# A change to a kernel

A Trainium2 kernel in raw Bass. Each change is traced through the code before it is run; then its result is given, and at the end why.

## The inputs

The reference program's inputs, by name, type and shape:

~~~text
x: float32 [8, 256, 128]
ctx_768: float32 [8, 512, 96]
mask_BxS2_bf1: bool [8, 512]
g_xattn: float32 [4]
g_ffn: float32 [4]
L0_xattn_Wq: float32 [128, 128]
L0_xattn_bq: float32 [128]
L0_xattn_Wk: float32 [96, 128]
L0_xattn_bk: float32 [128]
L0_xattn_Wv: float32 [96, 128]
L0_xattn_bv: float32 [128]
L0_xattn_Wo: float32 [128, 128]
L0_xattn_bo: float32 [128]
L0_ffn_W_exp: float32 [128, 512]
L0_ffn_b_exp: float32 [512]
L0_ffn_up_weights: float32 [9, 256, 2, 2]
L0_ffn_up_bias: float32 [512]
L0_ffn_down_weights: float32 [9, 256, 2, 2]
L0_ffn_W_con: float32 [512, 128]
L0_ffn_b_con: float32 [128]
L0_ffn_down_bias: float32 [128]
L1_xattn_Wq: float32 [128, 1024]
L1_xattn_Wk: float32 [96, 1024]
L1_xattn_Wv: float32 [96, 1024]
L1_xattn_Wo: float32 [1024, 128]
L1_xattn_bo: float32 [128]
L1_xattn_q_down: float32 [128, 32]
L1_xattn_q_up: float32 [32, 1024]
L1_xattn_q_alpha: float32 [1]
L1_xattn_k_down: float32 [96, 32]
L1_xattn_k_up: float32 [32, 1024]
L1_xattn_k_alpha: float32 [1]
L1_xattn_v_down: float32 [96, 32]
L1_xattn_v_up: float32 [32, 1024]
L1_xattn_v_alpha: float32 [1]
L1_xattn_o_down: float32 [1024, 32]
L1_xattn_o_up: float32 [32, 128]
L1_xattn_o_alpha: float32 [1]
L1_xattn_Wk_ipa: float32 [96, 1024]
L1_xattn_Wv_ipa: float32 [96, 1024]
L1_ffn_w_router: float32 [128, 8]
L1_ffn_w_up: float32 [7, 128, 512]
L1_ffn_w_gate: float32 [7, 128, 512]
L1_ffn_w_down: float32 [7, 512, 128]
L1_ffn_ws_up: float32 [128, 512]
L1_ffn_ws_gate: float32 [128, 512]
L1_ffn_ws_down: float32 [512, 128]
L2_xattn_Wq: float32 [128, 1024]
L2_xattn_Wk: float32 [96, 1024]
L2_xattn_Wv: float32 [96, 1024]
L2_xattn_Wo: float32 [1024, 128]
L2_xattn_bo: float32 [128]
L2_ffn_col_emb: float32 [16, 128]
L2_ffn_gate_w1: float32 [128, 64]
L2_ffn_gate_b1: float32 [64]
L2_ffn_gate_w2: float32 [64, 16]
L2_ffn_gate_b2: float32 [16]
L2_ffn_W_cols: float32 [16, 128, 32]
L2_ffn_b_cols: float32 [16, 32]
L2_ffn_proj_w: float32 [512, 128]
L2_ffn_proj_b: float32 [128]
L2_ffn_ln_g: float32 [128]
L2_ffn_ln_b: float32 [128]
L3_xattn_Wq: float32 [128, 128]
L3_xattn_Wk: float32 [96, 128]
L3_xattn_Wv: float32 [96, 128]
L3_xattn_Wo: float32 [128, 128]
L3_ffn_Wr: float32 [128, 8]
L3_ffn_br: float32 [8]
L3_ffn_W_up: float32 [4, 128, 341]
L3_ffn_b_up: float32 [4, 341]
L3_ffn_W_down: float32 [8, 341, 128]
L3_ffn_b_down: float32 [8, 128]
~~~

## The kernel

This version passes the check below. Parts that the changes do not touch are left out, as marked.

~~~python
from contextlib import ExitStack
import numpy as np
import concourse.bass as bass
from concourse import mybir
ALU = mybir.AluOpType
ACT = mybir.ActivationFunctionType
AXX = mybir.AxisListType.X
F32 = mybir.dt.float32
F16 = mybir.dt.float16
BF16 = mybir.dt.bfloat16
U8 = mybir.dt.uint8
U32 = mybir.dt.uint32
I32 = mybir.dt.int32
P = 128
B, SQ, D = 8, 256, 128
SK, DC = 512, 96
QT = SQ // P
KC = SK // P
NT = B * QT
HEADS = 16
# ... lines 21 to 24 left out
IPA = 4
RANK = 32
HIDE_ROW, HIDE_KEY = 30000.0, -30000.0
W_SCALE = 64.0
# ... lines 29 to 31 left out
def alloc(nc, ctx, name):
    def sb(n, shape, dt=F32):
        return ctx.enter_context(nc.sbuf_tensor(f"{name}_{n}", shape, dt))
    def ps(n, shape, dt=F32):
        return ctx.enter_context(nc.psum_tensor(f"{name}_{n}", shape, dt))
    def sem(n):
        SEMAPHORES.append(nc.alloc_semaphore(f"{name}_{n}"))
        return SEMAPHORES[-1]
    return sb, ps, sem
# ... lines 41 to 44 left out
    return ap[b] if isinstance(b, int) else ap[bass.ds(b, 1)].rearrange("a p n -> (a p) n")
LEAD = 10
# ... lines 47 to 52 stand in the diff
        self.opening_fill, self.lead_fill, self.step_fill = opening_fill, lead_fill, step_fill
        self.name, self.clip, self.bias, self.mask, self.out_bias, self.gate = name, clip, bias, mask, out_bias, gate
        self.dh = D // HEADS
        self.scale = self.dh ** -0.5
        self.shift_k = MASK_K if mask else 1.0
        self.turns = {}
        for key in self.bank_order():
# ... lines 60 to 66 stand in the diff
            out += {0: [("XT", b + 2)], 3: [("Q", b + 2)], 12: [("K", b + 2)], 14: [("V", b + 2)]}.get(h, [])
        if 1 <= b <= B:
# ... lines 69 to 75 stand in the diff
        out = self.opening()
        for n in self.steps():
            out += self.bank_uses(n)
        return out
    def filled(self, n):
# ... lines 81 to 101 stand in the diff
        kst = [sb(f"kst{i}", [P, NG, SK], F16) for i in range(3)]
        qst = [sb(f"qst{i}", [P, NG, SQ], F16) for i in range(3)]
# ... lines 104 to 109 left out
        r_sum, r_rows = sb("r_sum", [P, 4 * HEADS]), sb("r_rows", [P, QT, 2, P])
        row_ps = [ps(f"row_ps{i}", [P, QT, SK]) for i in range(2)]
# ... lines 112 to 120 stand in the diff
        rows_ready, max_ready = sem("rows_ready"), sem("max_ready")
        parts_step, parts_ready = sem("parts_step"), sem("parts_ready")
# ... lines 123 to 135 left out
        loads = [(wk[0:DC, :], dram["Wk"]), (wv[0:DC, :], dram["Wv"])]
# ... lines 137 to 140 left out
        if sh.out_bias:
            loads.append((bo[:, :], dram["bo"].unsqueeze(0)))
        @block.sync
        def _(sp):
            def load_ctx(p):
# ... lines 146 to 152 stand in the diff
                    sp.wait_ge(k_stacked, 16 * p)
                for s, part in enumerate((k_hi, k_lo, k_hi)):
                    sp.dma_start(rows[s], part[:, :]).then_inc(k_written, 16)
# ... lines 156 to 188 stand in the diff
                if p >= 1:
                    full(pool, ("XT", p - 1))
                for t in range(QT):
                    at = p * QT + t
                    ins = pool.tensor_scalar(xn[:, t, :], x_res[:, at, :], mv[:, at, 0:1], rstd[:, at:at + 1],
                                             ALU.subtract, ALU.mult)
                ins.then_inc(xn_ready, 1)
            def split_max(k):
                raw, kept, out = neg_max[k % 4][:, :, :], kept_max[:, :, :], shift_parts[k % 2]
                first, second = (out[:, :, :, 25 + i].rearrange("p t h -> p h t") for i in range(2))
# ... lines 199 to 207 left out
                else:
                    pool.tensor_scalar(first, raw, 1.0 / sh.shift_k, None, ALU.mult)
                    pool.tensor_scalar(kept, raw, 1.0 / sh.shift_k, None, ALU.mult).then_inc(parts_step, 1)
# ... lines 211 to 216 stand in the diff
            pool.wait_ge(zeroed, 1)
            for v in vst:
                sums = v[:, :, :, 2 * sh.dh:2 * sh.dh + 2].rearrange("p c (s i j) w -> p (c s) i j w", s=2, i=2)
                for i in range(2):
# ... lines 221 to 229 stand in the diff
                    split_max((n + 5) // HG)
                if h == 12 and 2 <= b + 3 < B:
                    normalise(b + 3)
# ... lines 233 to 237 left out
                if folding and n >= HEADS:
                    for _ in range(1 if n % 3 == 0 else 2):
# ... lines 240 to 242 left out
                        elif rows_done < folding.row_ops:
                            folding.row_op(pool, rows_done)
                            rows_done += 1
            if folding:
# ... lines 247 to 252 stand in the diff
                if name == "XT":
                    act.copy(xnT[:, :], bank[:, 0:SQ]).then_inc(bank_free, 1)
                elif name == "Q":
                    if p:
                        act.wait_ge(q_written, 48 * p)
                    act.activation(q_hi[:, :], bank[:, 0:SQ], ACT.Identity, bias=bq[:, 0:1]).then_inc(q_hi_ready, 1)
# ... lines 259 to 262 left out
                elif name == "V":
                    if p >= 3:
                        act.wait_ge(pv_ready, NG * (p - 2))
                    dst = vst[p % 3][:, :, :, :].rearrange("p c (s i j) w -> p (c s) i j w", s=2, i=2)
# ... lines 267 to 279 stand in the diff
                b, h = divmod(n, HEADS)
# ... lines 281 to 285 left out
                if 0 <= n < STEPS:
                    if n >= PROBS:
                        act.wait_ge(pv_ready, (n - PROBS) // HG + 1)
                    for half in range(2):
                        act.wait_ge(st_ready, 2 * n + half + 1)
                        act.activation(probs[n % PROBS][:, 2 * half:2 * half + 2, :], st_ps[half][:, :, :], ACT.Exp,
                                       scale=sh.scale).then_inc(exp_ready, 1)
# ... lines 293 to 298 left out
        def _(pe):
            def use(key):
# ... lines 301 to 303 left out
                if name == "XT":
                    pe.wait_ge(xn_ready, p + 1)
# ... lines 306 to 384 left out
            def keep_busy(r, count):
                for _ in range(count):
# ... lines 387 to 396 stand in the diff
                    pe.wait_ge(max_ready, min(n + LEAD - 1, STEPS))
                keep_busy(n + LEAD, sh.lead_fill if n < HG else sh.step_fill if n < STEPS and sh.filled(n) else 0)
# ... lines 399 to 410 left out
        def _(dve):
            def take(key):
# ... lines 413 to 425 left out
                elif name == "MT":
                    u = p // NG
                    dst = qst[u % 3][:, p % NG, :]
                    dve.tensor_tensor(dst, bank[:, :].bitcast(F16)[:, 0:SQ], dst, ALU.add).then_inc(bank_free, 1)
# ... lines 430 to 437 left out
                elif name == "OP":
                    x = x_res[:, p * QT:(p + 1) * QT, :]
                    dve.scalar_tensor_tensor(x, bank[:, 0:QT * D].rearrange("p (t n) -> p t n", t=QT),
                                             gates[:, sh.gate:sh.gate + 1], x, ALU.mult, ALU.add).then_inc(bank_free, 1)
            def measure(b):
# ... lines 443 to 447 left out
                for t in range(b * QT, (b + 1) * QT):
                    dve.bn_aggr(after[1][:, t, :], after[0][:, t, :])
            if sh.bias:
# ... lines 451 to 471 stand in the diff
                    if r % HG == 0 and r >= 4 * HG:
# ... lines 473 to 486 left out
PAIRS = HEADS // 2
# ... lines 488 to 492 left out
class Wide:
    def __init__(self, name, ipa, gate):
        self.name, self.ipa, self.gate = name, ipa, gate
        self.scale = 64 ** -0.5
        self.keys = SK - IPA if ipa else SK
        self.turns, self.hi_turns = {}, {}
        for n in self.steps():
            for key in self.uses(n):
                self.turns[key] = len(self.turns)
                if key[0] in ("K", "Q", "XT"):
                    self.hi_turns[key] = len(self.hi_turns)
# ... lines 504 to 514 left out
        b, at = divmod(n, PAIRS)
# ... lines 516 to 521 left out
        if at in (3, 4) and b == B:
# ... lines 523 to 526 left out
def wide_attention(nc, sh, dram, res, const, ready):
    x_res, gates, after = res
    ident, identh, ones, eps = const
    ipa = sh.ipa
    with ExitStack() as ctx:
        sb, ps, sem = alloc(nc, ctx, sh.name)
        wo, gated_bo, tails, sel_sum, sel_r = ready.wo, ready.bo, ready.tails, ready.sel_sum, ready.sel_r
# ... lines 534 to 538 left out
        ctxb = [sb(f"ctxb{i}", [P, SK]) for i in range(2)]
        ctx_hi, ctx_lo = ([sb(f"ctx_{part}{i}", [P, SK], F16) for i in range(2)] for part in ("hi", "lo"))
        mv = ready.mv
        lnv, rstd = sb("lnv", [P, NT]), sb("rstd", [P, NT])
# ... lines 543 to 568 left out
        preset, g_written, g_loaded = sem("preset"), sem("g_written"), sem("g_loaded")
        ctx_loaded, ctx_step, ctx_ready = [sem(f"ctx_loaded{i}") for i in range(2)], sem("ctx_step"), sem("ctx_ready")
        rstd_ready, xn_ready = sem("rstd_ready"), sem("xn_ready")
# ... lines 572 to 593 left out
            def load_ctx(b):
                if b >= 2:
                    sp.wait_ge(ctx_ready, b - 1)
                sp.dma_start(ctxb[b % 2][0:DC, :], dram["ctxT"][b]).then_inc(ctx_loaded[b % 2], 16)
# ... lines 598 to 948 left out
            def normalise(b, t):
                if b and t == 0:
                    full(dve, ("XT", b - 1))
                at = b * QT + t
                ins = dve.tensor_scalar(xn[:, t, :], x_res[:, at, :], mv[:, at, 0:1], rstd[:, at:at + 1],
                                        ALU.subtract, ALU.mult)
                if t == QT - 1:
                    ins.then_inc(xn_ready, 1)
# ... lines 957 to 1039 left out
def layernorm_all(nc, name, x_res, xn, xnT, const, mv, loads, later=()):
    ident, _, _, _, _, eps = const
    with ExitStack() as ctx:
        sb, ps, sem = alloc(nc, ctx, name + "n")
        lnv, rstd = sb("lnv", [P, NT]), sb("rstd", [P, NT])
        turned = [ps(f"turned{i}", [P, 4, P]) for i in range(2)]
        loaded = sem("loaded")
        rstd_ready = sem("rstd_ready")
        xn_ready = sem("xn_ready")
# ... lines 1049 to 1090 left out
    def __init__(self, nc, ctx, name, w):
        sb, _, sem = alloc(nc, ctx, name)
        hidden, stages = self.hidden, self.stages
        self.w = w
        self.w_exp, self.w_conT, self.b_exp = sb("w_exp", [P, hidden]), sb("w_conT", [P, hidden]), sb("b_exp", [1, hidden])
        self.up_bias, self.rows = sb("up_bias", [1, hidden]), sb("rows", [P, 2, D])
        self.up, self.down = sb("up", [P, stages, 1024]), sb("down", [P, stages, 1024])
        self.t = sb("t", [P, 4, hidden // 2])
        self.t_row = sb("t_row", [1, 4, hidden // 2])
        self.loaded = sem("loaded")
        self.matrix_step, self.row_step = sem("matrix_step"), sem("row_step")
    def load(self, act):
        w = self.w
        loads = [(self.w_exp[:, :], w["W_exp"]), (self.w_conT[:, :], w["W_conT"]), (self.b_exp[:, :], w["b_exp"].unsqueeze(0)),
                 (self.up_bias[:, :], w["up_bias"].unsqueeze(0)), (self.rows[:, 0, :], w["b_con"].partition_broadcast(P)),
                 (self.rows[:, 1, :], w["down_bias"].partition_broadcast(P))]
        for dst, src in ((self.up, w["up_weights"]), (self.down, w["down_weights"])):
            for n in range(self.stages):
                loads.append((dst[:, n, :], src[n].rearrange("k o i -> (k o i)").partition_broadcast(P)))
        for dst, src in loads:
# ... lines 1111 to 1114 left out
        wv = w.rearrange("p (b s o i) -> p b s o i", s=n, o=2, i=2)
        first, second = divmod(which, 2)
# ... lines 1117 to 1127 left out
        ins = eng.tensor_tensor(v[:, :, second, :], part[2 * second], part[2 * second + 1], ALU.add)
# ... lines 1129 to 1131 left out
        k, which = divmod(k, 6)
# ... lines 1133 to 1141 left out
        n, which = divmod(k, 6)
# ... lines 1143 to 1146 left out
    def __init__(self, nc, ctx, name, dram, ipa):
        def sb(n, shape, dt=F32):
            return ctx.enter_context(nc.sbuf_tensor(f"{name}_{n}", shape, dt, side="right"))
        _, _, sem = alloc(nc, ctx, name)
        inner = HEADS * 64
        self.wo, self.bo = sb("wo", [P, PAIRS, D]), sb("bo", [P, D])
        self.wq_pair, self.wk_pair, self.wv_pair = ([sb(f"{n}_{part}", [P, inner], F16) for part in ("hi", "lo")]
                                                    for n in ("wq", "wk", "wv"))
        self.tails = [sb(f"tail{m}", [P, SK], F16) for m in range(2)]
        self.low_rows = sb("low_rows", [P, 1])
        self.sel_sum, self.sel_r = sb("sel_sum", [P, 4, 32]), sb("sel_r", [P, PAIRS, P], F16)
        self.stats, self.mv = sb("stats", [P, NT, 6]), sb("mv", [P, NT, 2])
        if ipa:
            self.ki, self.vi = sb("ki", [P, PAIRS, B * IPA]), sb("vi", [P, PAIRS, B * IPA])
            self.sel_w = sb("sel_w", [P, B, HEADS * IPA])
            self.g_all = sb("g_all", [B * IPA, HEADS, D])
        self.wq, self.wk, self.wv = (sb(n, [P, inner]) for n in ("wq", "wk", "wv"))
        self.loaded, self.split_hi, self.split_lo = sem("loaded"), sem("split_hi"), sem("split_lo")
        self.splits = ((self.wk_pair, self.wk, DC), (self.wq_pair, self.wq, P), (self.wv_pair, self.wv, DC))
        self.loads = [(self.wk[0:DC, :], dram["Wk"]), (self.wq[:, :], dram["Wq"]), (self.wv[0:DC, :], dram["Wv"]),
                      (self.wo[:, :, :], dram["Wo"].rearrange("(i p) n -> p i n", p=P)),
                      (self.tails[0][:, :], dram["tail"][0]), (self.tails[1][:, :], dram["tail"][1]),
                      (self.low_rows[:, :], dram["low_rows"]), (self.sel_sum[:, :, :], dram["sel_sum"]),
                      (self.sel_r[:, :, :], dram["sel_r"]), (self.bo[:, :], dram["bo"].partition_broadcast(P))]
# ... lines 1171 to 1179 left out
    def __init__(self, nc, ctx, name, dram, ready, ident):
        def sb(n, shape, dt=F32):
            return ctx.enter_context(nc.sbuf_tensor(f"{name}_{n}", shape, dt, side="right"))
        _, ps, sem = alloc(nc, ctx, name)
        inner = HEADS * 64
        self.ready, self.ident = ready, ident
        self.wki, self.wvi, self.wide = sb("wki", [P, inner]), sb("wvi", [P, inner]), sb("wide", [P, inner])
        self.wqT = sb("wqT", [P, PAIRS, D])
        self.small, self.alpha = sb("small", [P, D]), sb("alpha", [P, 4])
        self.ctx_ipa = sb("ctx_ipa", [P, B, IPA])
        self.ps = [ps(f"ps{i}", [P, 512]) for i in range(4)]
        self.rows = {n: slice(RANK * i, RANK * (i + 1)) for i, n in enumerate("qkvo")}
        self.first, self.second, self.scaled = sem("first"), sem("second"), sem("scaled")
        self.product, self.merged, self.setup_pe, self.setup_sb = (
            sem(n) for n in ("product", "merged", "setup_pe", "setup_sb"))
        self.first_loads, self.second_loads = ready.loads[0:2], ready.loads[2:]
        for n in "kqvo":
            loads = [(self.wide[self.rows[n], :], dram["o_downT" if n == "o" else f"{n}_up"]),
                     (self.small[self.rows[n], 0:D if n in "qo" else DC], dram["o_up" if n == "o" else f"{n}_downT"])]
            if n in "kq":
                self.first_loads = self.first_loads + loads
            else:
                self.second_loads = self.second_loads + loads
        self.first_loads = self.first_loads + [(self.alpha[:, i:i + 1], dram[f"{n}_alpha"].partition_broadcast(P))
                                               for i, n in enumerate("qkvo")]
        self.second_loads = self.second_loads + [
            (self.wki[0:DC, :], dram["Wk_ipa"]), (self.wvi[0:DC, :], dram["Wv_ipa"]),
            (self.ctx_ipa[0:DC, :, :], dram["ctxT"].rearrange("b c n -> c b n")[:, :, SK - IPA:SK])]
    def issue(self, sp):
        for dst, src in self.first_loads:
            sp.dma_start(dst, src).then_inc(self.first, 16)
        for dst, src in self.second_loads:
            sp.dma_start(dst, src).then_inc(self.second, 16)
# ... lines 1213 to 1217 left out
        at = 2 * (k % 2)
# ... lines 1219 to 1250 left out
        at = 0 if second else 2
# ... lines 1252 to 1265 left out
        at = 2 * (k % 2)
# ... lines 1267 to 1292 left out
        at = 0 if second else 2
# ... lines 1294 to 1297 left out
    ident, _, _, _, ones, eps = const
    chunks, hidden = NT // 4, 512
    with ExitStack() as ctx:
        sb, ps, sem = alloc(nc, ctx, name)
        merge = Merge(nc, ctx, name + "w", ahead_dram, ahead, ident)
        stats, mv, lnv, rstd = sb("stats", [P, NT, 6]), sb("mv", [P, NT, 2]), sb("lnv", [P, NT]), sb("rstd", [P, NT])
        xn, x_hi, x_lo = sb("xn", [P, NT, D]), sb("x_hi", [P, NT * P], F16), sb("x_lo", [P, NT * P], F16)
        w_hi, w_lo = sb("w_hi", [P, hidden], F16), sb("w_lo", [P, hidden], F16)
        w_con, bias = sb("w_con", [P, 4, D]), sb("bias", [P, 4])
# ... lines 1307 to 1311 left out
        stats_ready, rstd_ready, xn_ready = sem("stats_ready"), sem("rstd_ready"), sem("xn_ready")
        turned, hi_ready, lo_ready = sem("turned"), sem("hi_ready"), sem("lo_ready")
        w_step, w_ready, row_step, shifted = sem("w_step"), sem("w_ready"), sem("row_step"), sem("shifted")
        up_ready, hid_ready, y_ready, y_taken = sem("up_ready"), sem("hid_ready"), sem("y_ready"), sem("y_taken")
# ... lines 1316 to 1336 left out
                def keep_busy(count):
                    for _ in range(count):
                        pe.matmul(up_ps[0][:, :], dense[:, 0:P], dense[:, :], start=True, stop=True)
# ... lines 1340 to 1438 left out
                def normalise(k):
                    for t in range(4 * k, 4 * k + 4):
                        ins = dve.tensor_scalar(xn[:, t, :], x_res[:, t, :], mv[:, t, 0:1], rstd[:, t:t + 1], ALU.subtract, ALU.mult)
                    ins.then_inc(xn_ready, 1)
# ... lines 1443 to 1495 left out
    def __init__(self):
        shared = [("shared", t) for t in range(NT)]
        self.jobs = shared[:AHEAD] + [("routed", i) for i in range(TILES)] + shared[AHEAD:]
        self.step_of = {job: s for s, job in enumerate(self.jobs)}
# ... lines 1500 to 1503 left out
def expert_ffn(nc, name, x_res, gates, const, io, coming, w):
    ident, ones = const[0], const[4]
    hidden = 512
    sh = Routed()
    jobs, steps = sh.jobs, len(sh.jobs)
    with ExitStack() as ctx:
        sb, ps, sem = alloc(nc, ctx, name)
# ... lines 1511 to 1515 left out
        wr, iota, before = sb("wr", [P, 8]), sb("iota", [P, 8]), sb("before", [P, P])
# ... lines 1517 to 1527 left out
        with ExitStack() as c2:
# ... lines 1529 to 1557 left out
            with nc.Block() as block:
# ... lines 1559 to 1664 left out
                    def split(n):
                        act.activation(wg_hi[:, n, :], wg[:, n, :], ACT.Copy, scale=W_SCALE)
                        act.activation(wu_hi[:, n, :], wu[:, n, :], ACT.Copy, scale=W_SCALE).then_inc(w_hi_ready, 1)
# ... lines 1668 to 1699 left out
                def _(dve):
                    def over_experts(a):
                        return a[:, :].unsqueeze(2).broadcast_to([P, NT, 8])
                    def split(n, k):
                        dve.wait_ge(w_hi_ready, k)
                        for src, hi, lo in ((wg, wg_hi, wg_lo), (wu, wu_hi, wu_lo)):
                            ins = dve.scalar_tensor_tensor(lo[:, n, :], src[:, n, :], W_SCALE, hi[:, n, :], ALU.mult, ALU.subtract)
                        ins.then_inc(w_ready, 1)
# ... lines 1708 to 1786 left out
                    for s in range(steps + 2):
                        if 2 <= s < steps:
                            hidden_values(s)
                        ahead = sh.routed_at(s + 2)
                        if ahead is not None:
                            dve.wait_ge(xt_hi_ready, ahead + 1)
# ... lines 1793 to 1804 left out
                    for k in range(4):
                        dve.wait_ge(got[k], 16 * 4)
                        for t in range(4 * k, 4 * k + 4):
                            dve.scalar_tensor_tensor(x_res[:, t, :], yg[:, t, :], w_tok[:, t:t + 1], x_res[:, t, :],
                                                     ALU.mult, ALU.add).then_inc(summed, 1)
                        for t in range(4 * k, 4 * k + 4):
                            dve.wait_ge(summed, t + 1)
                            ins = dve.bn_stats(coming.stats[:, t, :], x_res[:, t, :])
                        ins.then_inc(next_stats, 1)
# ... lines 1814 to 1820 stand in the diff
    half = NT // 2
    with ExitStack() as ctx:
        sb, ps, sem = alloc(nc, ctx, name)
        identh = io["identh"]
        col_emb, ce2, ce_s = sb("col_emb", [cols, D]), sb("ce2", [cols, D]), sb("ce_s", [cols, D])
# ... lines 1826 to 1831 left out
        proj_w, proj_b = sb("proj_w", [P, 4, D]), sb("proj_b", [P, D])
        ln_g, ln_b, iota = sb("ln_g", [P, D]), sb("ln_b", [P, D]), sb("iota", [P, cols])
        mv, lnv, rstd = io["mv"], sb("lnv", [P, NT]), sb("rstd", [P, NT])
# ... lines 1835 to 1837 left out
        gl, th, lg, z, eq, at, d, tz, num, den = (sb(n, [P, half, cols]) for n in (
            "gl", "th", "lg", "z", "eq", "at", "d", "tz", "num", "den"))
        top, first, total, p_top = sb("top", [P, half]), sb("first", [P, half]), sb("total", [P, half]), sb("p_top", [P, NT])
# ... lines 1841 to 1844 left out
        stats2, mv2, lnv2, rstd2 = sb("stats2", [P, NT, 6]), sb("mv2", [P, NT, 2]), sb("lnv2", [P, NT]), sb("rstd2", [P, NT])
# ... lines 1846 to 1850 left out
        ce_step, ce_ready, rstd_ready, rows_ready = (
            sem(n) for n in ("ce_step", "ce_ready", "rstd_ready", "rows_ready"))
        w_step, w1_ready, w_ready = sem("w_step"), sem("w1_ready"), sem("w_ready")
        xn_ready, turned, hi_ready, lo_ready = sem("xn_ready"), sem("turned"), sem("hi_ready"), sem("lo_ready")
        hg_ready, hg_taken, routed, act_route, choice = (
            sem(n) for n in ("hg_ready", "hg_taken", "routed", "act_route", "choice"))
        masked, mask_taken, up_ready, hid_ready = sem("masked"), sem("mask_taken"), sem("up_ready"), sem("hid_ready")
# ... lines 1858 to 1863 stand in the diff
            def _(sp):
                for dst, src in ((col_emb[:, :], w["col_emb"]), (w1[:, :], w["gate_w1"]), (b1[:, :], w["gate_b1"].unsqueeze(1)),
                                 (w2[:, :], w["gate_w2"]), (b2[:, :], w["gate_b2"].partition_broadcast(P)),
                                 (iota[:, :], io["c_iota16"])):
                    sp.dma_start(dst, src).then_inc(early, 16)
                for dst, src in ((w_cols[:, :].rearrange("p (c n) -> p c n", c=cols), w["W_cols"].rearrange("c p n -> p c n")),
                                 (b_cols[:, :], w["b_colsT"]),
                                 (expand[:, :, :], io["c_expand"]),
                                 (proj_w[:, :, :], w["proj_w"].rearrange("(c p) n -> p c n", p=P)),
# ... lines 1873 to 1878 stand in the diff
                pool.tensor_scalar(w1[:, :], w1[:, :], W_SCALE, None, ALU.mult).then_inc(w1_ready, 1)
# ... lines 1880 to 1885 left out
                pool.tensor_scalar(ln_b[:, :], ln_b[:, :], gates[:, 6:7], None, ALU.mult).then_inc(gain_ready, 1)
# ... lines 1887 to 1889 left out
                for k in range(chunks):
                    four = [P, 4, D]
                    pool.wait_ge(xn_ready, k + 1)
                    pool.tensor_tensor(xb[:, 4 * k:4 * k + 4, :], xn[:, 4 * k:4 * k + 4, :],
                                       proj_b[:, :].unsqueeze(1).broadcast_to(four), ALU.add).then_inc(xb_ready, 1)
                for k in range(chunks):
                    x = x_res[:, 4 * k:4 * k + 4, :]
                    pool.tensor_tensor(x, x, ln_b[:, :].unsqueeze(1).broadcast_to(four), ALU.add).then_inc(shifted, 1)
            @block.tensor
            def _(pe):
                def turn(k):
                    pe.wait_ge(xn_ready, k + 1)
# ... lines 1902 to 1963 left out
                def keep_busy(count):
                    for _ in range(count):
                        pe.matmul(up_ps[0][:, :], dense[:, 0:P], dense[:, :], start=True, stop=True)
# ... lines 1967 to 1993 left out
                for k in range(chunks):
                    if k == 1:
                        turn_mask(1)
                    for i in range(4):
# ... lines 1998 to 2003 stand in the diff
                    act.wait_ge(turned, k + 1)
# ... lines 2005 to 2011 left out
                def gate_value(h):
                    act.wait_ge(choice, HALF_STEPS * h + 1)
                    act.activation(th[:, :, :], gl[:, :, :], ACT.Tanh, scale=0.5).then_inc(act_route, 1)
                def distance(h):
                    act.wait_ge(choice, HALF_STEPS * h + 6)
                    act.activation(tz[:, :, :], d[:, :, :], ACT.Tanh, scale=0.5).then_inc(act_route, 1)
                def take_mask(h):
                    act.wait_ge(masked, h + 1)
                    act.activation(mask_T[h][:, :], mask_ps[:, :].bitcast(F16)[0:cols, :], ACT.Copy, scale=W_SCALE).then_inc(mask_taken, 1)
                def hidden_values(k, c):
# ... lines 2022 to 2025 left out
                    act.activation(hid[k % 2][c][:, :], up_ps[n % 2][:, :], ACT.Gelu, bias=b_cols[:, c:c + 1], scale=1.0 / W_SCALE)\
                       .then_inc(hid_ready, 1)
                act.wait_ge(early, 16 * 6)
                act.activation(w1_hi[:, :], w1[:, :], ACT.Copy, scale=W_SCALE).then_inc(w_step, 1)
                act.wait_ge(ce_step, 2)
                act.activation(ce_ln[:, :], ce_n[:, :], ACT.Ln).then_inc(ce_step, 1)
# ... lines 2032 to 2038 left out
                act.activation(norm_r[:, :], ln2[:, :], ACT.Exp, scale=-0.5).then_inc(rows_ready, 1)
# ... lines 2040 to 2046 left out
                act.activation(w_hi[:, :], w_cols[:, :], ACT.Copy, scale=W_SCALE).then_inc(w_step, 1)
# ... lines 2048 to 2062 left out
                for k in range(2, chunks):
                    for c in range(4):
                        hidden_values(k, c)
                act.wait_ge(y_step, 2 * chunks)
# ... lines 2067 to 2072 stand in the diff
                    return a.unsqueeze(2).broadcast_to([P, of, cols])
                def normalise(k):
                    for t in range(4 * k, 4 * k + 4):
                        ins = dve.tensor_scalar(xn[:, t, :], x_res[:, t, :], mv[:, t, 0:1], rstd[:, t:t + 1], ALU.subtract, ALU.mult)
                    ins.then_inc(xn_ready, 1)
# ... lines 2078 to 2082 left out
                def choose(h):
                    done = HALF_STEPS * h
                    tiles = slice(half * h, half * (h + 1))
# ... lines 2086 to 2088 left out
                    dve.tensor_tensor(lg[:, :, :], route_ps[h][:, 1, :, :], over(xn_r[:, tiles]), ALU.mult).then_inc(choice, 1)
                    dve.wait_ge(choice, done + 2)
                    dve.wait_ge(act_route, 2 * h + 1)
                    dve.scalar_tensor_tensor(z[:, :, :], th[:, :, :], 0.5, lg[:, :, :], ALU.mult, ALU.add).then_inc(choice, 1)
# ... lines 2093 to 2106 left out
                def weigh(h):
                    done = HALF_STEPS * h
                    tiles = slice(half * h, half * (h + 1))
# ... lines 2110 to 2156 left out
                dve.tensor_scalar(ce_s[:, :], col_emb[:, :], ce_r[:, 0:1], None, ALU.mult).then_inc(ce_step, 1)
# ... lines 2158 to 2177 left out
                dve.wait_ge(last, 2)
                dve.wait_ge(centred, chunks)
# ... lines 2180 to 2186 stand in the diff
    chosen = NT * P // experts
    rounds, tries = 10, 7
    spans = [(0, P), (P, P), (2 * P, width - 2 * P)]
    with ExitStack() as ctx:
        sb, ps, sem = alloc(nc, ctx, name)
# ... lines 2192 to 2196 left out
        same, before, masks = sb("same", [P, P]), sb("before", [P, P]), sb("masks", [P, rounds * tries], U32)
# ... lines 2198 to 2202 left out
        loaded, wu_loaded, wd_loaded = sem("loaded"), sem("wu_loaded"), sem("wd_loaded")
        rows_stored, out_stored = sem("rows_stored"), sem("out_stored")
        loads = [(wr[:, :], w["Wr"], loaded), (br[:, :], w["br"].partition_broadcast(P), loaded), (same[:, :], io["c_same"], loaded),
# ... lines 2206 to 2208 left out
        for c, (at, n) in enumerate(spans):
# ... lines 2210 to 2337 left out
        with ExitStack() as c2:
# ... lines 2339 to 2353 left out
            with nc.Block() as block:
# ... lines 2355 to 2447 left out
                def _(act):
# ... lines 2449 to 2453 left out
                    def hidden_values(g):
                        for c, (_, n) in enumerate(spans):
# ... lines 2456 to 2459 left out
                            act.activation(mid[g % 2][c][0:n, :], up_ps[k % 2][0:n, :], ACT.Silu, bias=bu[0:n, c, g:g + 1],
                                           scale=1.0 / W_SCALE).then_inc(mid_ready, 1)
# ... lines 2462 to 2509 left out
def program(nc, io, layers):
    SEMAPHORES.clear()
    with ExitStack() as ctx:
        sb, ps, sem = alloc(nc, ctx, "top")
        x_res = sb("x_res", [P, NT, D])
        gates = sb("gates", [P, 8])
        gates_in = sb("gates_in", [P, 8])
        ident, bsel, ones = sb("ident", [P, P]), sb("bsel", [P, P]), sb("ones", [P, SK])
        identb, identh = sb("identb", [P, P], BF16), sb("identh", [P, P], F16)
        cvec, eps = sb("cvec", [P, 2]), sb("eps", [P, 1])
        mask_in, mask_f = sb("mask_in", [B, SK], U8), sb("mask_f", [B, SK])
        mask_h = sb("mask_h", [B, SK], F16)
        dense = sb("dense", [P, SK], F16)
        zeros = sb("zeros", [P, D])
        after = sb("stats", [P, NT, 6]), sb("mv", [P, NT, 2])
        loaded, ready, stored = sem("loaded"), sem("ready"), sem("stored")
        mask_rows = io["scratch_mask"]
        zeroed, slots_cleared = sem("zeroed"), sem("slots_cleared")
        io = io | {"slots_cleared": slots_cleared, "mv": after[1]}
        with nc.Block() as block:
# ... lines 2530 to 2555 left out
            def _(dve):
                dve.memset(ones[:, :], 1.0)
                dve.memset(dense[:, :], 1.0)
                dve.memset(zeros[:, :], 0.0).then_inc(zeroed, 1)
                dve.memset(eps[:, :], EPS)
                dve.wait_ge(loaded, 7 * 16)
# ... lines 2562 to 2565 left out
        const = (ident, identb, cvec, bsel, ones, eps)
        def weights(prefix, names):
            return {n: io[f"{prefix}_{n}"] for n in names}
        def narrow_io(layer):
            return weights(f"{layer}_xattn", "Wq Wk Wv Wo_rows".split()) | {
                "ctxT": io["ctxT"], "sel": io["c_sel"], "k_scr": io[f"scratch_{layer}x_k"],
                "q_scr": io[f"scratch_{layer}x_q"]}
# ... lines 2573 to 2577 left out
        l2_io = wide_io | {"tail": io["c_tail"]} | weights("L2_xattn", wide_names)
        early = ExitStack()
        with ExitStack() as c2:
            folding = Butterflies(nc, c2, "L0w", weights("L0_ffn", "W_exp b_exp up_weights up_bias down_weights W_conT b_con "
# ... lines 2582 to 2588 stand in the diff
                ahead = WideWeights(nc, early, "L1w", l1_io, True)
                butterfly_ffn(nc, "L0f", x_res, gates, const, folding, ahead, l1_io, dense)
        if 2 in layers:
            wide_attention(nc, Wide("L1x", ipa=True, gate=1), l1_io, (x_res, gates, after), (ident, identh, ones, eps), ahead)
        early.close()
        if 3 in layers:
            ahead = WideWeights(nc, early, "L2w", l2_io, False)
            expert_ffn(nc, "L1f", x_res, gates, const, io, ahead,
                       weights("L1_ffn", "w_router w_up w_gate w_down ws_up ws_gate ws_down".split()))
        nc.clear_and_free_semaphores(SEMAPHORES)
        SEMAPHORES.clear()
        nc.all_engine_barrier()
# ... lines 2601 to 2613 stand in the diff
def constants():
    row = np.arange(P)
# ... lines 2616 to 2632 left out
    sel = np.zeros((P, HEADS), np.float32)
# ... lines 2634 to 2661 left out
def kernel(**inputs):
# ... lines 2663 to 2679 left out
    io = {n: nc.dram_tensor(f"in_{n}", a.shape, mybir.dt.from_np(a.dtype), kind="ExternalInput").ap()
          for n, a in arrays.items()}
    io["scratch_mask"] = nc.dram_tensor("scratch_mask", (B, SK), F16).ap()
    io["x_slots"] = nc.dram_tensor("x_slots", (TILES * P + NT * P, D), F32).ap()
    io["y_slots"] = nc.dram_tensor("y_slots", (TILES * P + 1, D), F32).ap()
    io["xn_rows"] = nc.dram_tensor("xn_rows", (NT * P, D), F32).ap()
    io["scratch_r"] = nc.dram_tensor("scratch_r", (HEADS, SQ), F32).ap()
    io["scratch_g"] = nc.dram_tensor("scratch_g", (64, B, D), F32).ap()
    for name in ("L0x", "L3x"):
        io[f"scratch_{name}_k"] = nc.dram_tensor(f"scratch_{name}_k", (32 * HEADS, SK), F16).ap()
        io[f"scratch_{name}_q"] = nc.dram_tensor(f"scratch_{name}_q", (32 * HEADS, SQ), F16).ap()
    io["out"] = nc.dram_tensor("out_x", (B, SQ, D), F32, kind="ExternalOutput").ap()
# ... lines 2692 to 2694 left out
~~~

## The check

Each version is built for the chip and then run in the instruction-level simulator with its race detector on. The run must end, and the outputs must be finite and agree with the reference within bounds. A version can fail by a data race, a semaphore race, a deadlock, NaN or inf, wrong values, a read of memory that it has not written, or a refusal by the build. The simulator fills memory that was never written with NaN and refuses most reads of bytes that still belong to an earlier tile.

## Change 1, to the kernel above

~~~diff
--- before.py
+++ after.py
@@ -47,6 +47,7 @@
 STEPS = B * HEADS
 PROBS = 8
 CLIP_ROOM = 75.0
+LEAD_USES = {-10: [("V", 0)], -9: [("XT", 1)], -8: [("K", 1)], -7: [("Q", 1)], -6: [("V", 1)]}
 class Narrow:
     def __init__(self, name, clip, bias, mask, out_bias, gate, opening_fill, lead_fill, step_fill, fill_always):
         self.fill_always = fill_always
@@ -60,7 +61,7 @@
             self.turns[key] = len(self.turns)
     def bank_uses(self, n):
         b, h = divmod(n, HEADS)
-        out = []
+        out = LEAD_USES.get(n, [])[:]
         if h % 4 == 1 and 0 <= (n + 3) // HG < STEPS // HG:
             out.append(("MT", (n + 3) // HG))
         if 0 <= n and b + 2 < B:
@@ -69,7 +70,7 @@
             out += {6: [("S", b - 1)], 8: [("R", b - 1)], 10: [("OP", b - 1)]}.get(h, [])
         return out
     def opening(self):
-        return [("K", 0), ("XT", 0), ("Q", 0), ("XT", 1), ("V", 0), ("K", 1), ("Q", 1), ("V", 1)]
+        return [("K", 0), ("XT", 0), ("Q", 0)]
     def steps(self):
         return range(-LEAD, STEPS + 12)
     def bank_order(self):
@@ -81,21 +82,46 @@
         return self.fill_always or not self.bank_uses(n - 1)
     def dve_caps(self, n):
         return True
-def narrow_attention(nc, sh, dram, res, const, folding=None):
+class NarrowAhead:
+    tiles = 2 * QT
+    def __init__(self, nc, ctx, name, dram):
+        def sb(n, shape, dt=F32):
+            return ctx.enter_context(nc.sbuf_tensor(f"{name}_{n}", shape, dt, side="right"))
+        _, _, sem = alloc(nc, ctx, name)
+        self.wq, self.wk, self.wv, self.wo = sb("wq", [P, D]), sb("wk", [P, D]), sb("wv", [P, D]), sb("wo", [P, 2, D])
+        self.sel, self.ctxb = sb("sel", [P, HEADS]), [sb(f"ctxb{i}", [P, SK]) for i in range(2)]
+        self.stats, self.mv = sb("stats", [P, NT, 6]), sb("mv", [P, NT, 2])
+        self.lnv, self.rstd = sb("lnv", [P, NT]), sb("rstd", [P, NT])
+        self.loaded, self.ctx_loaded = sem("loaded"), [sem(f"ctx_loaded{i}") for i in range(2)]
+        self.loads = [(self.wk[0:DC, :], dram["Wk"]), (self.wv[0:DC, :], dram["Wv"]), (self.wq[:, :], dram["Wq"]),
+                      (self.wo[:, :, :], dram["Wo_rows"]), (self.sel[:, :], dram["sel"])]
+        self.ctxT = dram["ctxT"]
+    def issue(self, sp):
+        for dst, src in self.loads:
+            sp.dma_start(dst, src).then_inc(self.loaded, 16)
+        for p in range(2):
+            sp.dma_start(self.ctxb[p][0:DC, :], self.ctxT[p]).then_inc(self.ctx_loaded[p], 16)
+def narrow_attention(nc, sh, dram, res, const, folding=None, ahead=None):
     x_res, gates, after = res
     ident, identh, ones, eps, dense = const
     clip, mask = sh.clip, sh.mask
     rk = DC + 1 if sh.bias else DC
     with ExitStack() as ctx:
         sb, ps, sem = alloc(nc, ctx, sh.name)
-        wq, wk, wv = sb("wq", [P, D]), sb("wk", [P, D]), sb("wv", [P, D])
-        wo = sb("wo", [P, 2, D])
         bq = sb("bq", [P, 1])
         bo = sb("bo", [1, D]) if sh.out_bias else None
-        sel = sb("sel", [P, HEADS])
-        ctxb = [sb(f"ctxb{i}", [P, SK]) for i in range(2)]
-        stats, mv = sb("stats", [P, NT, 6]), sb("mv", [P, NT, 2])
-        lnv, rstd = sb("lnv", [P, NT]), sb("rstd", [P, NT])
+        if ahead:
+            wq, wk, wv, wo, sel, ctxb = ahead.wq, ahead.wk, ahead.wv, ahead.wo, ahead.sel, ahead.ctxb
+            stats, mv, lnv, rstd = ahead.stats, ahead.mv, ahead.lnv, ahead.rstd
+        else:
+            wq, wk, wv = sb("wq", [P, D]), sb("wk", [P, D]), sb("wv", [P, D])
+            wo = sb("wo", [P, 2, D])
+            sel = sb("sel", [P, HEADS])
+            ctxb = [sb(f"ctxb{i}", [P, SK]) for i in range(2)]
+            stats, mv = sb("stats", [P, NT, 6]), sb("mv", [P, NT, 2])
+            lnv, rstd = sb("lnv", [P, NT]), sb("rstd", [P, NT])
+        tiles = range(ahead.tiles if ahead else 0, NT)
+        rest = slice(tiles.start, NT)
         xn, xnT = sb("xn", [P, QT, D]), sb("xnT", [P, SQ])
         k_hi, k_lo = sb("k_hi", [P, SK], F16), sb("k_lo", [P, SK], F16)
         q_hi, q_lo = sb("q_hi", [P, SQ], F16), sb("q_lo", [P, SQ], F16)
@@ -112,9 +138,13 @@
         st_ps = [ps(f"st_ps{i}", [P, KC // 2, SQ]) for i in range(2)]
         u_ps = ps("u_ps", [P, 2, SQ])
         bank = ps("bank", [P, 512])
-        loaded, preset, stats_ready, rstd_ready = sem("loaded"), sem("preset"), sem("stats_ready"), sem("rstd_ready")
-        zeroed = sem("zeroed")
-        ctx_loaded, xn_ready = [sem(f"ctx_loaded{i}") for i in range(2)], sem("xn_ready")
+        preset, stats_ready, rstd_ready = sem("preset"), sem("stats_ready"), sem("rstd_ready")
+        zeroed, bias_ready = sem("zeroed"), sem("bias_ready")
+        if ahead:
+            loaded, ctx_loaded = ahead.loaded, ahead.ctx_loaded
+        else:
+            loaded, ctx_loaded = sem("loaded"), [sem(f"ctx_loaded{i}") for i in range(2)]
+        xn_ready = sem("xn_ready")
         bank_full, bank_free = sem("bank_full"), sem("bank_free")
         q_hi_ready, q_written, q_stacked = sem("q_hi_ready"), sem("q_written"), sem("q_stacked")
         k_hi_ready, k_written, k_stacked = sem("k_hi_ready"), sem("k_written"), sem("k_stacked")
@@ -146,7 +176,7 @@
                 if p >= 2:
                     full(sp, ("V", p - 2))
                 sp.dma_start(ctxb[p % 2][0:DC, :], dram["ctxT"][p]).then_inc(ctx_loaded[p % 2], 16)
-            def stack_k(p):
+            def write_k(p):
                 rows = k_scr.rearrange("(h s d) n -> s h d n", h=HEADS, s=4)
                 been_read(sp, ("K", p))
                 if p:
@@ -156,33 +186,39 @@
                 if mask:
                     sp.dma_start(rows[3][:, 0, :], dram["mask_rows"][p].unsqueeze(0).broadcast_to([HEADS, SK]))\
                       .then_inc(k_written, 16)
+            def load_k(p):
                 sp.wait_ge(k_written, 16 * k_writes * (p + 1))
                 if p >= 3:
                     sp.wait_ge(st_ready, 2 * HEADS * (p - 2))
                 sp.dma_start(kst[p % 3][:, :, :], k_scr.rearrange("(g p) n -> p g n", g=NG)).then_inc(k_stacked, 16)
-            def stack_q(p):
+            def write_q(p):
                 rows = q_scr.rearrange("(h s d) n -> s h d n", h=HEADS, s=4)
                 been_read(sp, ("Q", p))
                 if p:
                     sp.wait_ge(q_stacked, 16 * p)
                 for s, part in enumerate((q_hi, q_hi, q_lo)):
                     sp.dma_start(rows[s], part[:, :]).then_inc(q_written, 16)
+            def load_q(p):
                 sp.wait_ge(q_written, 48 * (p + 1))
                 if p >= 3:
                     sp.wait_ge(st_ready, 2 * HEADS * (p - 2))
                 sp.dma_start(qst[p % 3][:, :, :], q_scr.rearrange("(g p) n -> p g n", g=NG)).then_inc(q_stacked, 16)
-            load_ctx(0)
-            for dst, src in loads:
-                sp.dma_start(dst, src).then_inc(loaded, 16)
-            load_ctx(1)
-            stack_k(0)
-            stack_q(0)
-            stack_k(1)
-            stack_q(1)
+            if not ahead:
+                load_ctx(0)
+                for dst, src in loads:
+                    sp.dma_start(dst, src).then_inc(loaded, 16)
+                load_ctx(1)
+            for p in range(2):
+                write_k(p)
+                write_q(p)
+                load_k(p)
+                load_q(p)
             for p in range(2, B):
                 load_ctx(p)
-                stack_q(p)
-                stack_k(p)
+                write_q(p)
+                load_q(p)
+                write_k(p)
+                load_k(p)
         @block.gpsimd
         def _(pool):
             def normalise(p):
@@ -211,6 +247,8 @@
                 pool.wait_ge(parts_step, k + 1)
                 pool.tensor_tensor(second, kept, first, ALU.subtract).then_inc(parts_ready, 1)
             folded = rows_done = 0
+            if ahead:
+                normalise(0)
             for v in vst:
                 ins = pool.memset(v[:, :, :, :], 0.0)
             ins.then_inc(zeroed, 1)
@@ -221,9 +259,12 @@
                     ins = pool.memset(sums[:, :, i, :, i], 1.0)
             ins.then_inc(preset, 1)
             pool.wait_ge(preset, 2)
+            if ahead:
+                normalise(1)
             pool.wait_ge(rstd_ready, 2)
-            normalise(0)
-            normalise(1)
+            if not ahead:
+                normalise(0)
+                normalise(1)
             for n in sh.steps():
                 b, h = divmod(n, HEADS)
                 if n % 4 == 3 and 0 <= (n + 5) // HG < STEPS // HG:
@@ -247,6 +288,11 @@
                 assert folded == folding.matrix_ops and rows_done == folding.row_ops
         @block.scalar
         def _(act):
+            def scales():
+                act.wait_ge(stats_ready, 2)
+                act.activation(lnv[:, rest], mv[:, rest, 1], ACT.Ln, bias=eps[:, 0:1]).then_inc(rstd_ready, 1)
+                act.wait_ge(rstd_ready, 1)
+                act.activation(rstd[:, rest], lnv[:, rest], ACT.Exp, scale=-0.5).then_inc(rstd_ready, 1)
             def take(key):
                 full(act, key)
                 name, p = key
@@ -267,13 +313,15 @@
                     src = bank[:, :].rearrange("p (c i j d) -> p c i j d", c=2 * KC, i=2, j=HG)
                     act.copy(dst[:, :, 0, :, 0:sh.dh], src[:, :, 0])
                     act.copy(dst[:, :, 1, :, sh.dh:2 * sh.dh], src[:, :, 1]).then_inc(bank_free, 1)
-            act.wait_ge(stats_ready, 2)
-            act.activation(lnv[:, :], mv[:, :, 1], ACT.Ln, bias=eps[:, 0:1]).then_inc(rstd_ready, 1)
-            act.wait_ge(rstd_ready, 1)
-            act.activation(rstd[:, :], lnv[:, :], ACT.Exp, scale=-0.5).then_inc(rstd_ready, 1)
-            act.wait_ge(preset, 2)
+            if not ahead:
+                scales()
+            if not sh.bias:
+                act.wait_ge(bias_ready, 1)
             for key in sh.opening():
                 take(key)
+            if ahead:
+                scales()
+            act.wait_ge(preset, 2)
             if folding:
                 folding.load(act)
             for n in sh.steps():
@@ -387,10 +435,11 @@
                     pe.matmul(row_ps[r % 2][:, 0, :], dense[:, 0:P], dense[:, :], start=True, stop=True)
             keep_busy(1, sh.opening_fill[0])
             pe.wait_ge(loaded, 16 * len(loads))
-            pe.wait_ge(preset, 2)
-            for key in sh.opening():
+            if sh.bias:
+                pe.wait_ge(preset, 2)
+            for at, key in enumerate(sh.opening()):
                 use(key)
-                keep_busy(1, sh.opening_fill[1])
+                keep_busy(1, sh.opening_fill[1 + at])
             for n in sh.steps():
                 b, h = divmod(n, HEADS)
                 if n + LEAD >= 2:
@@ -451,21 +500,26 @@
                 for c in ctxb:
                     dve.memset(c[DC:DC + 1, :], 1.0)
             else:
-                dve.memset(bq[:, :], 0.0)
+                dve.memset(bq[:, :], 0.0).then_inc(bias_ready, 1)
             for part in shift_parts:
                 ins = dve.memset(part[:, :, :, :], 0.0)
             ins.then_inc(preset, 1)
-            for t in range(NT):
-                ins = dve.bn_stats(stats[:, t, :], x_res[:, t, :])
-            ins.then_inc(stats_ready, 1)
-            dve.wait_ge(stats_ready, 1)
-            for t in range(NT):
-                ins = dve.bn_aggr(mv[:, t, :], stats[:, t, :])
-            ins.then_inc(stats_ready, 1)
+            def statistics():
+                for t in tiles:
+                    ins = dve.bn_stats(stats[:, t, :], x_res[:, t, :])
+                ins.then_inc(stats_ready, 1)
+                dve.wait_ge(stats_ready, 1)
+                for t in tiles:
+                    ins = dve.bn_aggr(mv[:, t, :], stats[:, t, :])
+                ins.then_inc(stats_ready, 1)
+            if not ahead:
+                statistics()
             dve.wait_ge(loaded, 16 * len(loads))
             for key in sh.opening():
                 if key[0] in ("Q", "K"):
                     take(key)
+            if ahead:
+                statistics()
             for n in sh.steps():
                 r = n + LEAD
                 if r < STEPS:
@@ -1814,7 +1868,7 @@
                         dve.wait_ge(next_stats, k + 1)
                         for t in range(4 * k, 4 * k + 4):
                             dve.bn_aggr(coming.mv[:, t, :], coming.stats[:, t, :])
-def column_ffn(nc, name, x_res, gates, const, io, w, dense):
+def column_ffn(nc, name, x_res, gates, const, io, w, dense, ahead):
     ident, _, _, _, ones, eps = const
     cols, neurons, gate_dim = 16, 32, 64
     hidden, chunks = cols * neurons, NT // 4
@@ -1858,6 +1912,7 @@
         gain_ready, xb_ready, shifted = sem("gain_ready"), sem("xb_ready"), sem("shifted")
         y_ready, y_taken, y_step, last = sem("y_ready"), sem("y_taken"), sem("y_step"), sem("last")
         weighed, centred = sem("weighed"), sem("centred")
+        next_rows, next_rstd = sem("next_rows"), sem("next_rstd")
         HALF_STEPS = 14
         with nc.Block() as block:
             @block.sync
@@ -1873,6 +1928,7 @@
                                  (proj_b[:, :], w["proj_b"].partition_broadcast(P)),
                                  (ln_g[:, :], w["ln_g"].partition_broadcast(P)), (ln_b[:, :], w["ln_b"].partition_broadcast(P))):
                     sp.dma_start(dst, src).then_inc(late, 16)
+                ahead.issue(sp)
             @block.gpsimd
             def _(pool):
                 pool.wait_ge(w_step, 1)
@@ -1998,6 +2054,8 @@
                         if k + 1 < chunks:
                             up(k + 1, i)
                         down(k, i)
+                pe.wait_ge(hid_ready, 4 * chunks)
+                keep_busy(24)
             @block.scalar
             def _(act):
                 def upper(k):
@@ -2067,6 +2125,11 @@
                 act.activation(lnv2[:, :], mv2[:, :, 1], ACT.Ln, bias=eps[:, 0:1]).then_inc(last, 1)
                 act.wait_ge(last, 1)
                 act.activation(rstd2[:, :], lnv2[:, :], ACT.Exp, scale=-0.5).then_inc(last, 1)
+                first = slice(0, ahead.tiles)
+                act.wait_ge(next_rows, 3)
+                act.activation(ahead.lnv[:, first], ahead.mv[:, first, 1], ACT.Ln, bias=eps[:, 0:1]).then_inc(next_rstd, 1)
+                act.wait_ge(next_rstd, 1)
+                act.activation(ahead.rstd[:, first], ahead.lnv[:, first], ACT.Exp, scale=-0.5)
             @block.vector
             def _(dve):
                 def over(a, of=half):
@@ -2180,7 +2243,17 @@
                 for t in range(NT):
                     if t % 4 == 0:
                         dve.wait_ge(shifted, t // 4 + 1)
-                    dve.scalar_tensor_tensor(x_res[:, t, :], u[:, t, :], rstd2[:, t:t + 1], x_res[:, t, :], ALU.mult, ALU.add)
+                    ins = dve.scalar_tensor_tensor(x_res[:, t, :], u[:, t, :], rstd2[:, t:t + 1], x_res[:, t, :], ALU.mult, ALU.add)
+                    if t == ahead.tiles - 1:
+                        ins.then_inc(next_rows, 1)
+                        dve.wait_ge(next_rows, 1)
+                        for i in range(ahead.tiles):
+                            ins = dve.bn_stats(ahead.stats[:, i, :], x_res[:, i, :])
+                        ins.then_inc(next_rows, 1)
+                        dve.wait_ge(next_rows, 2)
+                        for i in range(ahead.tiles):
+                            ins = dve.bn_aggr(ahead.mv[:, i, :], ahead.stats[:, i, :])
+                        ins.then_inc(next_rows, 1)
 def choice_ffn(nc, name, x_res, gates, const, io, w):
     ident, _, _, _, ones, _ = const
     experts, groups, width = 8, 4, 341
@@ -2582,7 +2655,7 @@
                                                          "down_bias".split()))
             if 0 in layers:
                 narrow_attention(nc, Narrow("L0x", clip=True, bias=True, mask=False, out_bias=True, gate=0,
-                                             opening_fill=(24, 6), lead_fill=2, step_fill=2, fill_always=True),
+                                             opening_fill=(24, 6, 6, 16), lead_fill=2, step_fill=2, fill_always=True),
                                  narrow_io("L0") | weights("L0_xattn", "bq bk bv bo".split()), (x_res, gates, None),
                                  (ident, identh, ones, eps, dense), folding)
             if 1 in layers:
@@ -2601,13 +2674,17 @@
         if 4 in layers:
             wide_attention(nc, Wide("L2x", ipa=False, gate=2), l2_io, (x_res, gates, after), (ident, identh, ones, eps), ahead)
         early.close()
+        l3_io = narrow_io("L3") | {"mask_rows": mask_rows}
+        third = ExitStack()
+        ahead = NarrowAhead(nc, third, "L3w", l3_io)
         if 5 in layers:
             column_ffn(nc, "L2f", x_res, gates, const, io | {"identh": identh},
-                       weights("L2_ffn", "col_emb gate_w1 gate_b1 gate_w2 gate_b2 W_cols b_colsT proj_w proj_b ln_g ln_b".split()), dense)
+                       weights("L2_ffn", "col_emb gate_w1 gate_b1 gate_w2 gate_b2 W_cols b_colsT proj_w proj_b ln_g ln_b".split()), dense, ahead)
         if 6 in layers:
             narrow_attention(nc, Narrow("L3x", clip=False, bias=False, mask=True, out_bias=False, gate=3,
-                                         opening_fill=(24, 6), lead_fill=3, step_fill=1, fill_always=False),
-                             narrow_io("L3") | {"mask_rows": mask_rows}, (x_res, gates, after), (ident, identh, ones, eps, dense))
+                                         opening_fill=(0, 6, 6, 16), lead_fill=3, step_fill=1, fill_always=False),
+                             l3_io, (x_res, gates, after), (ident, identh, ones, eps, dense), ahead=ahead)
+        third.close()
         if 7 in layers:
             choice_ffn(nc, "L3f", x_res, gates, const, io,
                        weights("L3_ffn", "Wr br W_up b_upT W_down b_down".split()))
~~~

### Trace

1. Hunks in order.
- `LEAD_USES`, `bank_uses`, `opening`: the opening shrinks to K0, XT0, Q0. V0, XT1, K1, Q1, V1 move to n = -10..-6 on the single `bank`.
- `NarrowAhead`: right-side tensors wq, wk, wv, wo, sel, ctxb, stats, mv, lnv, rstd, with semaphores `loaded` and `ctx_loaded`.
- `narrow_attention` setup: aliases those tensors, adds `tiles`, `rest` and `bias_ready`.
- SP: `stack_*` split into `write_*` and `load_*`.
- Pool: `normalise(0)` and `normalise(1)` move earlier when `ahead`.
- Act: `scales()` over `rest`, and the `preset` wait moves after the opening.
- PE: `preset` wait only with bias, four fill counts.
- DVE: `statistics()` over `tiles`, after the opening when `ahead`.
- `column_ffn`: `next_rows`, `next_rstd`, `ahead.issue(sp)`, PE `keep_busy(24)`, statistics of tiles 0..3.
- `program`: `l3_io`, `third`, new fill tuples.

2. Bank order. The new order is K0, XT0, Q0, V0, XT1, K1, Q1, V1, then MT 0 at n = -3 (h = 13, (n+3)//4 = 0). `turns` is built from `bank_order()`, which concatenates the same two sources, so counts follow. Does XT1 overwrite `xnT` before Q0 reads it? Act copies XT1 after taking Q0, and Q0's full bank means PE has finished with `xnT`. At n = -7, h = 9 but (n+3)//4 = -1, so no MT joins Q1. `LEAD_USES.get(n, [])[:]` is a copy, so `+=` does not grow the table.

3. Do the engines' step loops serve negative n? MT 0 at n = -3 already came through `bank_uses`, so negative steps were served for PE and DVE. The lines holding the act loop's takes (among 293 to 298) are left out; V, XT, K and Q of batch 2 onward already reach act through the same function.

4. SP cycle check. SP runs write_k(0), write_q(0), load_k(0), load_q(0), then batch 1. Row 0 at n = -10 needs batch 0 stacked, which needs only K0 and Q0 from the opening. K1 at n = -8 lets PE wait for `max_ready` 1 (n+LEAD-1 = 1), supplied by row 0. Batch 1 rows begin at r = 16, n = 6, long after Q1 at n = -7. write_k(1) waits `k_stacked` 16, and that load waited for all writes of batch 0, so no later write can fill an earlier count. For p = 2, Q at n = 3 precedes K at n = 12, matching write_q before write_k. No cycle.

5. Pool in L3. `normalise(0)` runs without a semaphore: who wrote mv and rstd columns 0 and 1? In `column_ffn` DVE wrote `ahead.mv`, and act wrote `ahead.rstd[:, first]` without an increment, as the block's last act instruction. The printed code passes results over a block end this way already: the last `bn_aggr(coming.mv...)` of `expert_ffn` carries no increment and closes its block. The engines likely meet at the block's end, though after `expert_ffn` `program` also calls `nc.all_engine_barrier()`. `normalise(1)` uses tiles 2 and 3, within `tiles = 2 * QT` = 4, and waits full XT0 before reusing `xn`. `normalise(2)` comes at n = -4, after `rstd_ready` 2. Tiles 4..15 written later by DVE and act are disjoint columns of mv and rstd.

6. Could that `rstd_ready` wait hang? Act runs opening, then `scales()`, which needs `stats_ready` 2; DVE runs K0 and Q0, then `statistics()`. K0 and Q0 need PE, which needs `xn_ready` 1 from `normalise(0)`, issued first on pool. In L0 statistics and scales run before the openings, and pool normalises after `rstd_ready` 2. Both chains end.

7. The removed `preset` wait on PE, L3. Preset covered vst zeros and ones, and `shift_parts`. Act still waits `preset` 2 before V0, its first write to vst, and its V0 `bank_free` precedes XT1 on PE, so PE inherits the order. Pool waits `preset` 2 before `split_max`, which feeds `parts_ready`. In L0, ctxb row 96 is set to 1.0 ahead of DVE's preset increment and PE keeps the wait there.

8. `bq` in L3: is it read before written? DVE memset increments `bias_ready`, and act waits for it before the opening. In L0 bq is loaded; PE waits `loaded` before Q0 fills the bank act reads.

9. Loads. `ahead.loads` has 5 entries; PE and DVE wait 16 * len(loads), a list partly left out (137 to 140). Printed are wk and wv, and wq, wo, sel remain to be loaded, giving 5 without bias, 80. ctx 0 and 1 each bring their own semaphore to 16, and `load_ctx(2)` follows full V0. A DMA in flight across the block end is covered by these semaphores.

10. DVE in `column_ffn`. At t = 3 the final update of row tile 3 increments `next_rows` to 1, DVE waits 1, four `bn_stats`, 2, waits, four `bn_aggr`, 3. Act waits 3, writes lnv, waits `next_rstd` 1, writes rstd. Do later tiles alter rows 0..3? t = 4..15 touch other tiles, and pool's `shifted` 1 precedes t = 0. The Trainium skill's Vector page warns that a same-engine read-after-write needs a semaphore; both waits are present.

11. Act binds a local `first`, shadowing the tile `first`. A use of the tile inside act's body would fail; the printed act lines use gl, th, d, tz, none `first`, and the selection work sits in DVE's `choose`.

12. PE `keep_busy(24)` overwrites `up_ps[0]`. Act's Gelu reads it and increments `hid_ready` 16 times in all; the wait is 4 * 4 = 16, so the last read is complete. The skill's PSUM page makes two engines on one bank an error, and this wait keeps them apart.

13. Fill tuples: indices 1..3 of four entries match three opening keys. Space: 1536 + 1024 + 64 + 4096 + 384 + 128 + 64 + 64 = 7360 bytes per partition added during `column_ffn`; `early` is closed first. The column total cannot be formed from printed lines. `l3_io` carries ctxT, sel, the weights and mask_rows.

14. Weighing: no printed line leaves an access unordered. The riskiest new access is pool's unguarded `normalise(0)` read of rstd, closed by the block boundary that also serves `coming.mv`. Remaining doubt lies in left-out loops and space. A pass is forecast.

Verdict before the run: it passes the check (chance of passing: 80 in 100).

### Result

The version passed the check. It also gave the right result on a Trainium2 chip.

## Why change 1 passed

A near version failed with a semaphore race:

~~~text
SemaphoreRace: Pool (I-26576) increments semaphore 178:L3x_preset from 1 to 2 and is not ordered after Activation (I-26824)'s wait for it >= 1, which can be met by DVE (I-29847) (incremented it to 1) and also by this update: on hardware the wait may pass after either.
~~~

From that version to this one:

~~~diff
--- before.py
+++ after.py
@@ -140,5 +140,5 @@
         bank = ps("bank", [P, 512])
         preset, stats_ready, rstd_ready = sem("preset"), sem("stats_ready"), sem("rstd_ready")
-        zeroed = sem("zeroed")
+        zeroed, bias_ready = sem("zeroed"), sem("bias_ready")
         if ahead:
             loaded, ctx_loaded = ahead.loaded, ahead.ctx_loaded
@@ -317,5 +317,5 @@
                 scales()
             if not sh.bias:
-                act.wait_ge(preset, 1)
+                act.wait_ge(bias_ready, 1)
             for key in sh.opening():
                 take(key)
@@ -501,5 +501,5 @@
                     dve.memset(c[DC:DC + 1, :], 1.0)
             else:
-                dve.memset(bq[:, :], 0.0)
+                dve.memset(bq[:, :], 0.0).then_inc(bias_ready, 1)
             for part in shift_parts:
                 ins = dve.memset(part[:, :, :, :], 0.0)
~~~

The easiest place to break is the new wait ahead of activation's opening in L3. The passing kernel used `act.wait_ge(preset, 2)` there, and needing both increments is unambiguous. The change moves that wait after the opening, yet Q0 still reads `bias=bq[:, 0:1]`, which DVE zeroes.

The near version waited `act.wait_ge(preset, 1)`. `preset` has two sources, DVE after the `shift_parts` memsets and Pool after the ones in `vst`. The message states the deciding fact: the wait for >= 1 "can be met by DVE (I-29847)" and also by Pool (I-26576), which is not ordered after the wait; in the printed code it is not ordered after DVE's increment either. Pool's increment would say nothing about `bq`.

This version gives the fact its own semaphore. `dve.memset(bq[:, :], 0.0).then_inc(bias_ready, 1)` is the only printed increment of `bias_ready`, on the producing instruction, and `act.wait_ge(bias_ready, 1)` can be met by it alone. The remaining printed waits on `preset` ask for 2, so either arrival order serves them. In L0 `sh.bias` is true, so neither line runs.

Whether the near version would have read a stale `bq` on a chip is not run; this version's chip result was right.

The trace in hindsight. The forecast was right. Step 8 decided it: the memset increments `bias_ready` and activation waits for it before the opening. It did not ask why `preset` could not serve, the question that separates the near version; step 7 listed what `preset` covers without naming its two incrementing engines as a hazard. The last step ranked `normalise(0)` as riskiest instead.

Recounted: 7360 bytes, 16 for `hid_ready`, 3 for `next_rows`, MT 0 at n = -3.

Steps 3, 9 and 11 rested partly on left-out lines, and step 5 inferred the block-end meeting from `expert_ffn`. The pass settles those doubts for the simulator, with space and the build; the right chip result agrees.

To carry over. When a wait for all of a semaphore's increments is split so that one engine needs only one producer's work, check whether another engine's increment can meet the smaller count; a separate semaphore on the producing instruction removes that ambiguity.
